# A change to a kernel

A Trainium2 kernel in raw Bass. Each change is traced through the code before it is run; then its result is given, and at the end why.

## The inputs

From the reference program:

~~~python
kernel_name = 'mk_gnn_ffn_d2_gnn_r16_5e4a3f'
~~~

The reference program's inputs, by name, type and shape:

~~~text
x: float32 [3125, 256]
src: int32 [53125]
dst: int32 [53125]
L0_gnn_Wl0: float32 [256, 512]
L0_gnn_bl0: float32 [512]
L0_gnn_Wr0: float32 [256, 512]
L0_gnn_gamma0: float32 [512]
L0_gnn_beta0: float32 [512]
L0_gnn_Wl1: float32 [512, 512]
L0_gnn_bl1: float32 [512]
L0_gnn_Wr1: float32 [512, 512]
L0_gnn_gamma1: float32 [512]
L0_gnn_beta1: float32 [512]
L0_gnn_Wl2: float32 [512, 256]
L0_gnn_bl2: float32 [256]
L0_gnn_Wr2: float32 [512, 256]
L0_gnn_gamma2: float32 [256]
L0_gnn_beta2: float32 [256]
L0_ffn_W_fx: float32 [256, 512]
L0_ffn_b_fx: float32 [512]
L0_ffn_W_x: float32 [256, 512]
L0_ffn_b_x: float32 [512]
L0_ffn_W_slice: float32 [64, 64]
L0_ffn_b_slice: float32 [64]
L0_ffn_W_q: float32 [64, 64]
L0_ffn_W_k: float32 [64, 64]
L0_ffn_W_v: float32 [64, 64]
L0_ffn_W_out: float32 [512, 256]
L0_ffn_b_out: float32 [256]
L0_ffn_temperature: float32 [1, 8, 1, 1]
L1_gnn_W1: float32 [256, 256]
L1_gnn_b1: float32 [256]
L1_gnn_W2: float32 [256, 256]
L1_gnn_b2: float32 [256]
L1_gnn_a: float32 [1]
L1_ffn_Wr: float32 [256, 8]
L1_ffn_br: float32 [8]
L1_ffn_ln_g: float32 [8, 256]
L1_ffn_ln_b: float32 [8, 256]
L1_ffn_W1: float32 [8, 256, 1024]
L1_ffn_b1: float32 [8, 1024]
L1_ffn_W2: float32 [8, 1024, 256]
L1_ffn_b2: float32 [8, 256]
~~~

## The kernel

This version passes the check below. Parts that the changes do not touch are left out, as marked.

~~~python
import concourse.bass as bass
from concourse import mybir
from contextlib import ExitStack, contextmanager
P = 128
N = 3125
EDGES = 53125
F = 256
HID = 512
T = -(-N // P)
TAIL = N - (T - 1) * P
BT = 5
NB = T // BT
BC = BT * P
HB = BC // 2
# ... lines 15 to 33 left out
ALU, ACT, AX = mybir.AluOpType, mybir.ActivationFunctionType, mybir.AxisListType
class Order:
    def __init__(self, eng, sem):
        self.eng, self.sem, self.base, self.n, self.turn, self.per = eng, sem, 0, 0, None, 0
    def mark(self, ins):
        ins.then_inc(self.sem, 1)
        self.n += 1
    def settle(self):
        if self.turn is None:
            self.eng.wait_ge(self.sem, self.base + self.n)
        else:
            self.eng.wait_ge(self.sem, self.turn * self.per + (self.base + self.n))
    @contextmanager
    def loop(self, count, per):
        self.base, self.n = self.base + self.n, 0
        with self.eng.Fori(0, count) as i:
            self.turn, self.per = i, per
            yield i
            assert self.n == per, (self.n, per)
        self.base, self.n, self.turn = self.base + count * per, 0, None
    @contextmanager
    def loop_from(self, first, end, per):
        self.base, self.n = self.base + self.n - first * per, 0
# ... lines 57 to 60 left out
        self.base, self.n, self.turn = self.base + end * per, 0, None
def build(nc, x, src, dst, w, out):
    ctx = ExitStack()
    with ctx:
# ... lines 65 to 70 left out
        def runs(ap, **k):
            return ap.rearrange("p (a b) -> p a b", **k)
# ... lines 73 to 81 left out
        harena = sb("harena", [P, 12864])
# ... lines 83 to 85 left out
        wr = sb("wr", [P, 2048])
        feat = sb("feat", [P, 4, BC])
        late = sb("late", [P, T * P])
        wxs = sb("wxs", [P, 2, HID])
        ident = sb("ident", [P, P])
        ident16 = sb("ident16", [P, P], fp16)
        ones = sb("ones", [P, P])
        ones16 = sb("ones16", [P, P], fp16)
# ... lines 94 to 103 left out
        amax = sb("amax", [P, T])
        sc = sb("sc", [P, 4])
        sc1 = sb("sc1", [1, 4])
        slice_bias = sb("slice_bias", [1, HID])
        chunk = [ring[:, :].bitcast(fp16)[:, q * BT * BC:(q + 1) * BT * BC].rearrange("p (s c) -> p s c", s=BT)
                 for q in range(NB)]
        chunk_flat = [ring[:, :].bitcast(fp16)[:, q * BT * BC:(q + 1) * BT * BC] for q in range(NB)]
        h16 = harena[:, :].bitcast(fp16)
# ... lines 112 to 116 left out
        ps = ctx.enter_context(nc.psum_tensor("ps", [P, 8, 512], fp32))
        ps16 = ps[:, :, :].bitcast(fp16)
# ... lines 119 to 146 left out
        urow = feat[:, 2:4, :].rearrange("p a b -> p (a b)").rearrange("p (t c) -> p t c", c=F)
        stage_rows = runs(harena[:, 6432:6432 + T * F], a=T)
# ... lines 149 to 162 left out
        weight_sum = late[:, 2600:2600 + HID]
        zero_row = harena[0:1, 9728:9728 + HID]
        wout = wl[0:DH, :].rearrange("p (h o) -> p h o", h=HEADS)
        wfx = wr[:, 0:1024].rearrange("p (d c) -> p d c", d=2)
        wconv = [wr[:, 1024 + k * 512:1536 + k * 512].rearrange("p (d c) -> p d c", d=2) for k in range(2)]
        bconv = [late[:, k * F:(k + 1) * F] for k in range(2)]
        slope = late[:, 512:513]
# ... lines 170 to 177 stand in the diff
        evec = late[:, 768:768 + 96]
        xn = runs(tarena[:, T * F:2 * T * F], a=T)
        got = [runs(tarena[:, k * T * F:(k + 1) * T * F], a=T) for k in range(2)]
        w1e = [ring[:, s * 4096:s * 4096 + 2048].rearrange("p (d h) -> p d h", d=2) for s in range(2)]
        w2e = [ring[:, s * 4096 + 2048:(s + 1) * 4096].rearrange("p (k o) -> p k o", k=EK) for s in range(2)]
        hT = [harena[:, s * 2048:(s + 1) * 2048].rearrange("p (k n) -> p k n", k=EK) for s in range(2)]
        xin = [runs(harena[:, 4096 + s * CT * F:4096 + (s + 1) * CT * F], a=CT) for s in range(2)]
        xeT = [runs(harena[:, 5120 + s * 2 * CAP:5120 + (s + 1) * 2 * CAP], a=2) for s in range(2)]
        yrow = [runs(harena[:, 6144 + s * CT * F:6144 + (s + 1) * CT * F], a=CT) for s in range(2)]
# ... lines 187 to 207 left out
        chunk_used = [sem(f"chunk_used{q}") for q in range(NB)]
        wr_in, wl_in, wr1_in, wl1_in, w2_in = map(sem, ("wr_in", "wl_in", "wr1_in", "wl1_in", "w2_in"))
        dve_order, pool_order = sem("dve_order"), sem("pool_order")
        ln_var, ln_std, bn_done = map(sem, ("ln_var", "ln_std", "bn_done"))
        sc_col, sc_row, sc_pow, sc_all, sc_ready = map(sem, ("scale_columns", "scale_across", "scale_power", "scale_spread", "scale_ready"))
        ad_ps, ad_sb = sem("ad_transposed"), sem("ad_copied")
        ad_out = [sem(f"ad_stored{s}") for s in range(2)]
        def fresh(tag, *names):
            return [sem(f"{tag}_{n}") for n in names]
        ent = [fresh(f"in{l}", "rows", "hi", "lo", "tps", "tcopied", "rps", "rdone") for l in range(3)] + [fresh("in3", "rows", "lo", "tps")]
        agg = [fresh(f"agg{l}", "mean", "ops", "odone") for l in range(3)]
        deg, degdone = fresh("agg0", "deg", "degdone")
        ffn_w, conv_w, moe_w = sem("ffn_weights_in"), sem("conv_weights_in"), sem("moe_weights_in")
# ... lines 221 to 228 stand in the diff
        e_in = [sem(f"chunk_rows_in{s}") for s in range(2)]
        w1_in = [sem(f"expert_W1_in{s}") for s in range(2)]
        w2e_in = [sem(f"expert_W2_in{s}") for s in range(2)]
        y_out = [sem(f"chunk_stored{s}") for s in range(2)]
        e_tps, e_xe, e_hps, e_gelu, e_yps, e_y = fresh("expert", "transposed", "inputs", "hidden", "gelus", "outputs", "rows_out")
        gathered = [sem(f"gathered{b}") for b in range(NB)]
        m_x, out_stored = fresh("moe", "x", "out_stored")
        block = ctx.enter_context(nc.Block())
        def nodes(b):
            return bass.ds(b * BC, BC)
        def two(ap):
            return ap.rearrange("p (h c) -> p h c", h=2)
        def three_stages(blocks, first, second, third, third_early=False):
            def turn(t, i):
                first(t, i)
                if third_early and (not isinstance(t, int) or t >= 2):
                    third(t - 2, (i - 2) % BT)
                if not isinstance(t, int) or t >= 1:
                    second(t - 1, (i - 1) % BT)
                if not third_early and (not isinstance(t, int) or t >= 2):
                    third(t - 2, (i - 2) % BT)
            for t in range(BT):
                turn(t, t)
            with blocks as b:
                for i in range(BT):
                    turn(b * BT + i, i)
            if third_early:
                third(T - 2, BT - 2)
            second(T - 1, BT - 1)
# ... lines 258 to 263 stand in the diff
        PASSES = [1, 2, 1]
        FIRST = [0, NB, 3 * NB, 4 * NB]
        @block.sync
        def _(sp):
            sp.wait_ge(filled, 2)
            cut = (P - 1) * EC
            for a, e in ((0, src), (1, dst)):
# ... lines 271 to 285 left out
            for c0 in range(0, SLOTS // P * F, AROW // 2):
                c1 = min(c0 + AROW // 2, SLOTS // P * F)
                sp.dma_start(tok_zero[:, c0:c1], zeros16.bitcast(fp32)[:, 0:c1 - c0]).then_inc(tok_zeroed, 16)
            with sp.Fori(0, NG // LOOK - 1) as i:
                for s in range(LOOK):
                    sp.wait_ge(compared, LOOK * i + (s + 1))
                    sp.dma_start(krow[:, s, :], key_rows[bass.ds(i * (LOOK * GE) + (s + LOOK) * GE, GE)].partition_broadcast(P)).then_inc(krow_in[s], 16)
            sp.wait_ge(scattered, NG * GQ * 16)
            def load_chunks(table, b, done):
                for q in range(NB):
                    sp.wait_ge(chunk_used[q], done)
                    sp.dma_start(chunk_flat[q], table[:, bass.ds(b, 1), q * BT * BC:(q + 1) * BT * BC].rearrange("p o e -> p (o e)")).then_inc(chunk_in[q], 16)
# ... lines 298 to 306 left out
            for q in range(NB):
                sp.wait_ge(chunk_used[q], FIRST[3] + 4 * NB + 1)
            sp.wait_ge(r_act, 2)
            for k0, k1, c0 in ((0, EK, 0), (EK, EK + 2, 64), (EK + 2, EV, 80)):
                sp.dma_start(evec_rows[:, :, k0:k1].rearrange("e p k -> p e k"),
                             evec[:, c0:c0 + EXPERTS * (k1 - k0)].rearrange("p (e k) -> p e k", e=EXPERTS), allow_slow_non_contiguous=True).then_inc(e_vec_out, 16)
# ... lines 313 to 351 left out
        def _(pool):
# ... lines 353 to 374 left out
            nc.gpsimd.tensor_copy(ident16[:, :], ident[:, :]).then_inc(consts_ready, 1)
# ... lines 376 to 392 left out
            pool.wait_ge(chunk_used[NB - 1], FIRST[3] + 1)
# ... lines 394 to 400 left out
            for k in range(2):
                pool.dma_start(wconv[k], w[f"L1_gnn_W{k + 1}"].rearrange("(d p) f -> p d f", p=P)).then_inc(conv_w, 16)
                pool.dma_start(bconv[k], w[f"L1_gnn_b{k + 1}"].partition_broadcast(P)).then_inc(conv_w, 16)
            pool.dma_start(slope, w["L1_gnn_a"].partition_broadcast(P)).then_inc(conv_w, 16)
# ... lines 405 to 410 left out
            with pool.Fori(0, NB) as b:
                for i in range(BT):
                    pool.wait_ge(f_sw, b * BT + (i + 1))
                    pool.wait_ge(f_sum, b * BT + (i + 1))
                    pool.nop(nofuse=True)
                    nc.gpsimd.tensor_tensor(weight_sum, weight_sum, sweight[:, i % 3, :], ALU.add).then_inc(f_sum, 1)
            pool.wait_ge(ffn_w, 16 * 7)
            nc.gpsimd.tensor_tensor(xrows[:, :, :], xrows[:, :, :], bout.unsqueeze(1).to_broadcast([P, T, F]), ALU.add).then_inc(f_bias, 1)
            rows, tps = conv[0:2]
            pool.wait_ge(c_h, NB)
            with pool.Fori(0, NB) as b:
                for i in range(BT):
# ... lines 423 to 429 stand in the diff
            pool.wait_ge(r_dve, 5)
            pool.wait_ge(tok_zeroed, 16 * 3)
            for t in range(T):
                for k in range(2):
                    nc.gpsimd.indirect_dma_start(out=tok_in, out_offset=bass.IndirectOffsetOnAxis(ap=slot_in[:, k, t:t + 1], axis=0),
                                                 in_=xn[:, t, :], in_offset=None).then_inc(tok_sorted, 16)
# ... lines 436 to 442 left out
        def _(act):
            def wait(s, value):
                act.wait_ge(s, value)
                if not isinstance(value, int):
                    act.nop(nofuse=True)
            act.sem_inc(ad_out[0], 16)
            act.sem_inc(ad_out[1], 16)
            act.sem_inc(ad_sb, 1)
            for l in range(3):
                act.sem_inc(ent[l][1], 1)
                act.sem_inc(ent[l][4], 1)
                act.sem_inc(ent[l][6], 1)
# ... lines 455 to 464 left out
            def ln_sqrt(k):
                wait(ln_var, k)
                nc.scalar.activation(ln_s[:, :], ln_r[:, :], ACT.Sqrt).then_inc(ln_std, 1)
            def bn_sqrt(k, n):
                wait(ln_var, k)
                nc.scalar.activation(bn_k[:, 1, 0:n], bn_k[:, 0, 0:n], ACT.Sqrt).then_inc(ln_std, 1)
            def products_done(l, b, fo, nfo):
                _, _, _, _, _, rps, rdone = ent[l]
                wait(rps, b * nfo + (fo + 2))
# ... lines 474 to 477 left out
            wait(vec_in, 16 * 9)
            wait(zeroed, 16 * (NB + 1))
            wait(tok_zeroed, 16 * 3)
            wait(fold_dve, 5)
            rows, hi, lo, tps, tcopied, rps, rdone = ent[0]
            hh, _ = halves(F)
            with act.Fori(0, NB) as b:
                for i in range(BT):
                    wait(rows, b * BT + (i + 1))
                    nc.scalar.activation(hh[:, bass.ds(b * BT + i, 1), :], urow[:, i:i + 1, :], ACT.Copy, scale=LN_SCALE).then_inc(hi, 1)
                wait(tps, b + 2)
                wait(rps, b * 4 + 1)
                nc.scalar.activation(feat[:, 0:2, :], ps[:, 0:4, :].rearrange("p (f k) c -> p f (k c)", f=2)[:, :, 0:BC], ACT.Copy).then_inc(tcopied, 1)
                for fo in range(4):
                    products_done(0, b, fo, 4)
            with act.Fori(0, NB) as b:
                for q in range(NB):
                    store, s = astore[q % 2], q % 2
                    wait(ad_out[s], b * (16 * (3 - s)) + 16 * (q // 2 + 1))
                    for i in range(BT):
                        n = q * BT + i
                        wait(ad_ps, b * (NB * BT) + (n + 1))
                        nc.scalar.activation(store[:, i, :], ps16[:, 6 + n % 2, 0:BC], ACT.Copy).then_inc(ad_sb, 1)
                    wait(ad_sb, b * (NB * BT) + ((q + 1) * BT + 1))
                    act.dma_start(ad[:, q, bass.ds(b * (BT * BC), BT * BC)], store.rearrange("p i c -> p (i c)")).then_inc(ad_out[s], 16)
            bn_sqrt(2, 4)
            for l in (1, 2):
                rows, hi, lo, tps, tcopied, rps, rdone = ent[l]
                nfo = DIMS[l][1]
                hh, _ = halves(HID)
                wait(bn_done, l)
                if l == 1:
                    wait(sc_ready, 1)
                with act.Fori(0, NB) as b:
                    wait(tps, b * BT + 1)
                    wait(rps, b * nfo + 1)
                    for f in range(4):
                        nc.scalar.activation(feat[:, f, :], tfeat[:, f, nodes(b)], ACT.Relu,
                                             bias=bn_k[:, 3, f:f + 1], scale=bn_k[:, 0, f:f + 1]).then_inc(rows, 1)
                    for i in range(BT):
                        wait(tps, b * BT + (i + 2))
                        t = bass.ds(b * BT + i, 1)
                        if l == 1:
                            nc.scalar.activation(hh[:, t, :], ps[:, i % 4:i % 4 + 1, :], ACT.Copy, scale=sc[:, 0:1]).then_inc(hi, 1)
                        else:
                            nc.scalar.activation(stage_rows[:, t, :], ps[:, i % 4:i % 4 + 1, 0:F], ACT.Copy).then_inc(hi, 1)
                    for fo in range(nfo):
                        products_done(l, b, fo, nfo)
                if l == 2:
                    hh, _ = halves(F)
                    wait(sc_ready, 2)
                    with act.Fori(0, T) as t:
                        nc.scalar.activation(hh[:, bass.ds(t, 1), :], stage_rows[:, bass.ds(t, 1), :], ACT.Copy, scale=sc[:, 0:1]).then_inc(tcopied, 1)
                bn_sqrt(2 + l, nfo)
            rows, lo, tps = ent[3]
            wait(bn_done, 3)
            with act.Fori(0, NB) as b:
                wait(tps, b * BT + 1)
                for f in range(2):
                    nc.scalar.activation(feat[:, f, :], tfeat[:, f, nodes(b)], ACT.Relu,
# ... lines 538 to 544 stand in the diff
                wait(tps, b * BT + (base + BT + i + 1))
                nc.scalar.activation(columns, ps[:, bank, 0:F].rearrange("p (f c) -> p f c", f=2), ACT.Copy).then_inc(tcp, 1)
            def f_copy(t, i):
                wait(f_tps, t + 1)
                nc.scalar.activation(feat[:, 0:2, i * P:(i + 1) * P], ps[:, 7, 0:F].rearrange("p (f c) -> p f c", f=2), ACT.Copy).then_inc(f_tcp, 1)
            def f_exps(t, i):
                wait(f_sub, t + 2)
                nc.scalar.activation(logit[:, i % 3, :], logit[:, i % 3, :], ACT.Exp).then_inc(f_exp, 1)
            def f_weights(t, i):
                wait(f_used, t + (BT + 1))
                nc.scalar.activation(tfeat[:, :, bass.ds(t * P, P)], ps[:, 2 + i % 2, :].rearrange("p (k c) -> p k c", k=4), ACT.Copy).then_inc(f_swc, 1)
            three_stages(act.Fori(1, NB), f_copy, f_exps, f_weights)
            wait(f_dve, 6)
            nc.scalar.activation(att, att, ACT.Exp, scale=DH ** -0.5).then_inc(f_act, 1)
            wait(f_swc, T + 2)
            with act.Fori(0, NB) as b:
                for i in range(BT):
# ... lines 562 to 586 stand in the diff
                    transposed_copy(b, i, r_tps, r_tcp, i % 2, feat[:, 0:2, i * P:(i + 1) * P])
            ln_sqrt(8)
            wait(r_dve, 1)
            nc.scalar.activation(gate2, gate2, ACT.Exp).then_inc(r_act, 1)
            wait(r_pe, 1)
            nc.scalar.activation(evec, ps[:, 6, 0:96], ACT.Copy).then_inc(r_act, 1)
            with act.Fori(0, CHUNKS // 2) as g:
                for s in range(2):
                    for k in range(EK):
                        wait(e_hps, g * (2 * EK) + (s * EK + k + 1))
                        nc.scalar.activation(hT[s][:, k, :], ps[:, k % 4, 0:CAP], ACT.Gelu, bias=evc[s][:, k:k + 1]).then_inc(e_gelu, 1)
        @block.vector
        def _(dve):
# ... lines 600 to 602 left out
            for s in (ent[0][2], ent[1][2], ent[2][2], ent[3][1], degdone):
                dve.sem_inc(s, 1)
            for l in range(3):
                dve.sem_inc(agg[l][0], 1)
                dve.sem_inc(agg[l][2], 1)
            def step(ins):
                o.mark(ins)
                o.settle()
# ... lines 611 to 630 left out
            V.reciprocal(rtemp[0:1, :], temp_row).then_inc(fold_dve, 1)
# ... lines 632 to 661 left out
            def normalized(dst_ap, t, rows=xrows):
                return V.tensor_scalar(dst_ap, rows[:, bass.ds(t, 1), :].rearrange("p o c -> p (o c)"), ln_mv[:, bass.ds(t, 1), 0], ln_r[:, bass.ds(t, 1)],
                                       ALU.subtract, ALU.mult)
            def half_scale(k, cols):
                V.tensor_reduce(sc[:, 2:3], amax[:, 0:cols], AX.X, ALU.max).then_inc(sc_col, 1)
                dve.wait_ge(sc_row, k)
                step(V.tensor_reduce(sc1[:, 0:1], ps[0:1, 7, 0:P], AX.X, ALU.max))
                step(V.tensor_scalar(sc1[:, 1:2], sc1[:, 0:1], 1e-30, None, ALU.max))
                V.tensor_scalar(sc1[:, 2:3].bitcast(i32), sc1[:, 1:2].bitcast(i32), 0x7F800000, None, ALU.bitwise_and).then_inc(sc_pow, 1)
                dve.wait_ge(sc_all, k)
                step(V.tensor_scalar(sc[:, 1:2], ps[:, 7, P:P + 1], 2.0 ** -13, None, ALU.mult))
                V.reciprocal(sc[:, 0:1], sc[:, 1:2]).then_inc(sc_ready, 1)
# ... lines 674 to 693 left out
            rows, hi, lo, tps, tcopied, rps, rdone = ent[0]
            hh, hl = halves(F)
# ... lines 696 to 709 left out
            for l in range(3):
# ... lines 711 to 757 left out
                V.tensor_tensor(bn_k[:, 3, 0:nfo], vec[l][:, 2, 0:nfo], bn_k[:, 1, 0:nfo], ALU.subtract).then_inc(bn_done, 1)
                if l == 0:
# ... lines 760 to 764 left out
                    rows, hi, lo, tps, tcopied, rps, rdone = ent[1]
                    hh, hl = halves(HID)
                    dve.wait_ge(sc_ready, 1)
                    for k, n in ((0, 3), (1, 2)):
                        dve.wait_ge(ad_out[k], 16 * (n * NB + 1))
                    with dve.Fori(0, NB) as b:
                        for i in range(BT):
                            dve.wait_ge(hi, b * BT + (i + 2))
                            t = bass.ds(b * BT + i, 1)
                            V.scalar_tensor_tensor(out=hl[:, t, :], in0=ps[:, i % 4:i % 4 + 1, :], scalar=sc[:, 0:1], in1=hh[:, t, :],
                                                   op0=ALU.mult, op1=ALU.subtract).then_inc(lo, 1)
                elif l == 1:
                    rows, hi, lo, tps, tcopied, rps, rdone = ent[2]
                    with dve.Fori(0, NB) as b:
                        for i in range(BT):
                            dve.wait_ge(hi, b * BT + (i + 2))
                            V.tensor_reduce(amax[:, bass.ds(b * BT + i, 1)], ps[:, i % 4, 0:F], AX.X, ALU.max,
                                            apply_absolute_value=True).then_inc(lo, 1)
                    dve.wait_ge(lo, T + 1)
                    half_scale(2, T)
                    hh, hl = halves(F)
                    dve.wait_ge(sc_ready, 2)
                    with dve.Fori(0, T) as t:
                        dve.wait_ge(tcopied, t + 2)
                        V.scalar_tensor_tensor(out=hl[:, bass.ds(t, 1), :], in0=stage_rows[:, bass.ds(t, 1), :], scalar=sc[:, 0:1],
                                               in1=hh[:, bass.ds(t, 1), :], op0=ALU.mult, op1=ALU.subtract).then_inc(lo, 1)
                else:
                    rows, lo, tps = ent[3]
                    with dve.Fori(0, NB) as b:
                        for i in range(BT):
                            dve.wait_ge(tps, b * BT + (i + 2))
                            t = bass.ds(b * BT + i, 1)
                            V.tensor_tensor(xrows[:, t, :], ps[:, i % 4:i % 4 + 1, 0:F], xrows[:, t, :], ALU.add).then_inc(lo, 1)
            H8 = "p (h g) -> p h g"
# ... lines 799 to 804 stand in the diff
            dve.wait_ge(chunk_used[NB - 1], FIRST[3] + 1)
            V.memset(zero_row, 0.0).then_inc(f_zero, 1)
            layernorm_stats(5)
            def f_normal(t, i):
                dve.wait_ge(f_used, t + 1)
                normalized(urow[:, i, :], t).then_inc(f_rows, 1)
            def f_shift(t, i):
# ... lines 812 to 814 left out
                step(V.tensor_reduce(hmax[:, s, :], logit[:, s, :].rearrange(H8, h=HEADS), AX.X, ALU.max))
                V.tensor_tensor(logit[:, s, :].rearrange(H8, h=HEADS), logit[:, s, :].rearrange(H8, h=HEADS),
                                hmax[:, s, :].unsqueeze(2).to_broadcast([P, HEADS, G]), ALU.subtract).then_inc(f_sub, 1)
# ... lines 818 to 835 left out
            V.reciprocal(rnorm, rnorm).then_inc(f_dve, 1)
# ... lines 837 to 846 left out
            V.tensor_tensor(a4, lg4, hmax[0:DH, 0, :].unsqueeze(2).to_broadcast([DH, HEADS, G]), ALU.subtract).then_inc(f_dve, 1)
            dve.wait_ge(f_act, 1)
            step(V.tensor_reduce(hsum[0:DH, 0, :], a4, AX.X, ALU.add))
            step(V.reciprocal(hrec[0:DH, 0, :], hsum[0:DH, 0, :]))
            V.tensor_tensor(a4, a4, hrec[0:DH, 0, :].unsqueeze(2).to_broadcast([DH, HEADS, G]), ALU.mult).then_inc(f_dve, 1)
# ... lines 852 to 857 left out
                half = slice(k * DH, (k + 1) * DH)
                V.tensor_copy(pmat[half, :, :].rearrange("p k o -> p (k o)"), ps[half, 3 + 2 * k:5 + 2 * k, :].rearrange("p k c -> p (k c)")).then_inc(f_dve, 1)
            dve.wait_ge(f_bias, 1)
            with dve.Fori(0, NB) as b:
                for i in range(BT):
                    dve.wait_ge(f_rps, b * BT + (BT + i + 1))
                    t = bass.ds(b * BT + i, 1)
# ... lines 865 to 912 stand in the diff
                            ins = V.scalar_tensor_tensor(out=zrows[:, i, :], in0=ps[:, i, 0:F], scalar=rdeg[:, i:i + 1], in1=bconv[c // 2],
                                                         op0=ALU.mult, op1=ALU.add)
                            if i < BT - 1:
                                o.mark(ins)
                        ins.then_inc(c_read, 1)
                        dve.wait_ge(c_read, b + (c * NB + 2))
                        if c == 3:
                            for i in range(BT):
                                o.mark(normalized(urows[:, i, :], b * BT + i))
                            o.settle()
                            step(V.tensor_tensor(zrows, zrows, urows, ALU.add))
# ... lines 924 to 929 stand in the diff
            dve.wait_ge(c_x, NB)
            layernorm_stats(7)
            with o.loop(NB, BT) as b:
                for i in range(BT + 2):
                    if i < BT:
                        dve.wait_ge(r_tps, b * BT + (i + 1))
                        normalized(urow[:, i, :], b * BT + i).then_inc(r_rows, 1)
                        o.mark(normalized(rows2[:, bass.ds(b * BT + i, 1), :].rearrange("p o c -> p (o c)"), b * BT + i))
                    if i >= 2:
                        dve.wait_ge(r_lg, b * BT + (i - 1))
                        V.tensor_copy(lgt[:, bass.ds(b * BT + i - 2, 1), :].rearrange("p o e -> p (o e)"), ps[:, 2 + i % 2, 0:EXPERTS]).then_inc(r_lgc, 1)
            o.settle()
            layernorm_stats(8, rows2)
            with dve.Fori(0, T) as t:
                normalized(xn[:, bass.ds(t, 1), :].rearrange("p o c -> p (o c)"), t, rows2).then_inc(e_xn, 1)
# ... lines 945 to 957 left out
            V.tensor_tensor(gate2, top2, top1, ALU.subtract).then_inc(r_dve, 1)
# ... lines 959 to 1031 left out
        def _(pe):
            M = nc.tensor.matmul
            pe.sem_inc(ent[3][2], 1)
            for l in range(3):
                pe.sem_inc(ent[l][3], 1)
                pe.sem_inc(ent[l][5], 1)
            for l in range(3):
                pe.sem_inc(agg[l][1], 1)
# ... lines 1040 to 1052 left out
            M(ps[:, 7, 0:HEADS], ones[0:1, :], rtemp[0:1, :], start=True, stop=True).then_inc(fold_pe, 1)
# ... lines 1054 to 1060 left out
            def products(l, b, nfi, nfo, weights):
                _, _, _, _, _, rps, rdone = ent[l]
# ... lines 1063 to 1070 left out
            rows, hi, lo, tps, tcopied, rps, rdone = ent[0]
            pe.wait_ge(wr_in, 16)
            pe.wait_ge(fold_dve, 5)
            with pe.Fori(0, NB) as b:
                pe.wait_ge(rows, b * BT + BT)
                pe.wait_ge(tcopied, b + 1)
                for i in range(BT):
                    for f in range(2):
                        c = i * P
                        ins = nc.tensor.transpose(ps[:, 2 * f + c // 512, c % 512:c % 512 + P], urow[:, i, f * P:(f + 1) * P], ident[:, :])
                ins.then_inc(tps, 1)
                pe.wait_ge(tcopied, b + 2)
                products(0, b, 2, 4, wr2)
            def aggregate(l, b, k, width, at_rows=None):
                n = b * PASSES[l] + (FIRST[l] + k)
                hh, hl = halves(width)
                pe.wait_ge(agg[l][0], b * (2 * PASSES[l]) + (2 * k + 1))
                if l == 0:
# ... lines 1089 to 1111 stand in the diff
                                    ins = M(ps[:, 2 * f + h, 0:HB], part[:, t, (2 * k + f) * P:(2 * k + f + 1) * P], chunk[q][:, s, h * HB:(h + 1) * HB],
                                            start=(t == 0 and part is hh), stop=(t == T - 1 and part is hl))
                    ins.then_inc(chunk_used[q], 1)
            def mean_products(l, b, nfi, nfo):
                mean, ops, odone = agg[l]
                pe.wait_ge(mean, (b + 1) * (2 * PASSES[l]) + 1)
                if l == 0:
                    pe.wait_ge(degdone, b + 2)
                    pe.wait_ge(ad_sb, (b + 1) * (NB * BT) + 1)
                for fo in range(nfo):
                    pe.wait_ge(odone, b * nfo + (fo if fo >= 2 else 1))
                    k = 4 + 2 * (fo % 2)
                    for h in range(2):
                        for d in range(nfi):
                            ins = M(ps[:, k + h, 0:HB], wl2[:, d, fo * P:(fo + 1) * P], feat[:, d, h * HB:(h + 1) * HB],
                                    start=(d == 0), stop=(d == nfi - 1))
                    ins.then_inc(ops, 1)
            def half_scale(k):
                pe.wait_ge(sc_col, k)
                M(ps[0:1, 7, 0:P], sc[:, 2:3], ident[:, :], start=True, stop=True).then_inc(sc_row, 1)
                pe.wait_ge(sc_pow, k)
                M(ps[:, 7, P:P + 1], ones[0:1, :], sc1[:, 2:3], start=True, stop=True).then_inc(sc_all, 1)
# ... lines 1134 to 1142 left out
            rows, hi, lo, tps, tcopied, rps, rdone = ent[1]
            pe.wait_ge(wr1_in, 16)
            pe.wait_ge(sc_ready, 1)
            with pe.Fori(0, NB) as b:
                pe.wait_ge(rows, b * 4 + 4)
                for i in range(BT):
                    pe.wait_ge(lo, b * BT + (2 if i == 4 else 1))
                    for f in range(4):
                        ins = nc.tensor.transpose(ps[:, i % 4, f * P:(f + 1) * P], feat[:, f, i * P:(i + 1) * P], ident[:, :])
                    ins.then_inc(tps, 1)
                products(1, b, 4, 4, wr2)
            pe.wait_ge(lo, T + 1)
# ... lines 1155 to 1160 left out
            rows, hi, lo, tps, tcopied, rps, rdone = ent[2]
# ... lines 1162 to 1176 left out
            rows, lo, tps = ent[3]
# ... lines 1178 to 1219 left out
            M(ps[0:DH, 6, :], ones[:, 0:DH], weight_sum, start=True, stop=True).then_inc(f_pe, 1)
# ... lines 1221 to 1249 left out
            for h in range(HEADS):
                c = (h // 2) * F
                ins = M(ps[:, 3 + 2 * (h % 2) + c // 512, c % 512:c % 512 + F], outT[:, (h // 2) * P:(h // 2 + 1) * P], wout[:, h, :], start=True, stop=True)
            ins.then_inc(f_pe, 1)
            pe.wait_ge(f_dve, 11)
            with pe.Fori(0, NB) as b:
                for i in range(BT):
                    pe.wait_ge(f_slot, b * BT + (i + 1))
                    pe.wait_ge(f_x, b * BT + (2 if i == 4 else 1))
                    for k in range(4):
                        ins = M(ps[:, i % 4, 0:F], feat[:, k, i * P:(i + 1) * P], pmat[:, k, :], start=(k == 0), stop=(k == 3))
                    ins.then_inc(f_rps, 1)
            def turned(b, i, rows, tps, tcp, base=0):
                pe.wait_ge(rows, b * BT + (base + i + 1))
                pe.wait_ge(tcp, b * BT + (base + max(i - 1, 0) + 1))
                for f in range(2):
# ... lines 1266 to 1290 stand in the diff
                        pe.wait_ge(chunk_in[q], b * 16 + 16 * (FIRST[3] + c * NB + 1))
                        for s in range(BT):
# ... lines 1293 to 1300 stand in the diff
            with pe.Fori(0, NB) as b:
                for i in range(BT + 1):
                    if i < BT:
                        turned(b, i, r_rows, r_tps, r_tcp)
                    if i >= 1:
                        j = i - 1
                        pe.wait_ge(r_tcp, b * BT + (j + 2))
                        pe.wait_ge(r_lgc, b * BT + (max(j - 1, 0) + 1))
                        for d in range(2):
                            M(ps[:, 2 + j % 2, 0:EXPERTS], feat[:, d, j * P:(j + 1) * P], wroute[:, d, :], start=(d == 0), stop=False)
                        M(ps[:, 2 + j % 2, 0:EXPERTS], ones[0:1, :], broute, start=False, stop=True).then_inc(r_lg, 1)
            nc.tensor.transpose(ps[:, 6, 0:96], evec_in, ident[0:96, 0:96]).then_inc(r_pe, 1)
            pe.wait_ge(r_dve, 2)
            flat = picked.rearrange("p t e -> p (t e)")
            M(ps[:, 4, 0:T * EXPERTS], tri[:, :], flat, start=True, stop=True)
            M(ps[:, 5, 0:T * EXPERTS], ones[:, :], flat, start=True, stop=True).then_inc(r_pe, 1)
# ... lines 1317 to 1324 left out
            def hidden(xe, gelu, wi, s):
                pe.wait_ge(w1_in[s], wi)
                pe.wait_ge(e_xe, xe)
                for k in range(EK):
                    if k >= 4:
                        pe.wait_ge(e_gelu, gelu + (k - 3))
# ... lines 1331 to 1333 left out
            def outputs(gelu, y, wi, s):
                pe.wait_ge(w2e_in[s], wi)
                pe.wait_ge(e_gelu, gelu)
# ... lines 1337 to 1371 left out
~~~

## The check

Each version is built for the chip and then run in the instruction-level simulator with its race detector on. The run must end, and the outputs must be finite and agree with the reference within bounds. A version can fail by a data race, a semaphore race, a deadlock, NaN or inf, wrong values, a read of memory that it has not written, or a refusal by the build. The simulator fills memory that was never written with NaN and refuses most reads of bytes that still belong to an earlier tile.

## Change 1, to the kernel above

~~~diff
--- before.py
+++ after.py
@@ -170,8 +170,12 @@
         rdeg = late[:, 520:520 + BT]
         rows2 = tarena[:, 0:T * F].rearrange("p (t c) -> p t c", t=T)
         zrows, negrows, urows = (runs(tarena[:, (T + k * BT) * F:(T + (k + 1) * BT) * F], a=BT) for k in range(3))
-        hh1 = h16[:, 0:T * (F + 2)].rearrange("p (t c) -> p t c", t=T)
-        hl1 = h16[:, T * (F + 2):T * (F + 2) + T * F].rearrange("p (t c) -> p t c", t=T)
+        conv_halves = []
+        for k in range(2):
+            c0 = k * T * (2 * F + 2)
+            conv_halves.append((runs(h16[:, c0:c0 + T * (F + 2)], a=T), runs(h16[:, c0 + T * (F + 2):c0 + T * (2 * F + 2)], a=T)))
+        wsquare = late[:, 530:532]
+        wnorm = late[:, 532:534]
         wroute = late[:, 600:600 + 2 * EXPERTS].rearrange("p (d e) -> p d e", d=2)
         broute = late[0:1, 616:616 + EXPERTS]
         evec_in = late[0:96, 640:640 + P]
@@ -221,8 +225,9 @@
         f_zero, f_rows, f_tps, f_tcp, f_lg, f_sub, f_exp, f_sw, f_used, f_swc = fresh(
             "ffn", "zeros", "rows", "transposed", "copied", "logits", "shifted", "exps", "weights", "weights_used", "weightsT_copied")
         f_pe, f_dve, f_act, f_bias, f_sum, f_slot, f_rps, f_x = fresh("ffn", "pe", "dve", "act", "bias_added", "weights_summed", "slots_filled", "out_rows", "x")
-        conv = fresh("conv_entry", "rows", "transposed", "copied", "products", "staged", "largest")
-        c_ones, c_hi, c_lo, c_read, c_max, c_h, c_x = fresh("conv", "ones", "hi", "lo", "sums_read", "largest", "hidden", "x")
+        conv = fresh("conv_entry", "rows", "transposed", "copied", "products", "hi", "lo")
+        c_ones, c_square, c_norm, c_sum, c_deg, c_hi, c_read, c_h, c_x = fresh(
+            "conv", "ones", "squares", "norms", "squares_summed", "degrees", "hi", "sums_read", "hidden", "x")
         r_rows, r_tps, r_tcp, r_lg, r_lgc = fresh("route", "rows", "transposed", "copied", "logits", "logits_copied")
         r_dve, r_pe, r_act, r_trash = fresh("route", "dve", "pe", "act", "trash")
         e_vec_out, tok_zeroed, e_xn, tok_sorted = fresh("expert", "vectors_stored", "rows_zeroed", "rows", "rows_sorted")
@@ -258,6 +263,8 @@
             if not third_early:
                 third(T - 2, BT - 2)
             third(T - 1, BT - 1)
+        def nothing(t, i):
+            pass
         def before(i):
             return 2 if i >= 1 else 1
         DIMS = [(2, 4), (4, 4), (4, 2)]
@@ -423,7 +430,7 @@
                     pool.wait_ge(tps, b * BT + (T + i + 1))
                     pool.nop(nofuse=True)
                     nc.gpsimd.tensor_copy(urow[:, i:i + 1, :], rows2[:, bass.ds(b * BT + i, 1), :]).then_inc(rows, 1)
-            pool.wait_ge(c_x, 1)
+            pool.wait_ge(c_x, NB)
             o.mark(nc.gpsimd.iota(trash_i, pattern=[[0, 1]], base=SLOTS, channel_multiplier=1))
             nc.gpsimd.iota(chunk_no_i, pattern=[[1, CHUNKS]], base=0, channel_multiplier=0).then_inc(r_trash, 1)
             pool.wait_ge(e_xn, T)
@@ -538,7 +545,7 @@
                                          bias=bn_k[:, 3, f:f + 1], scale=bn_k[:, 0, f:f + 1]).then_inc(rows, 1)
             act.sem_inc(f_tcp, 1)
             act.sem_inc(f_swc, 2)
-            for s in (conv[2], conv[4], r_tcp, e_gelu):
+            for s in (conv[2], r_tcp, e_gelu):
                 act.sem_inc(s, 1)
             ln_sqrt(5)
             def transposed_copy(b, i, tps, tcp, bank, columns, base=0):
@@ -562,25 +569,28 @@
                     wait(f_rps, b * BT + (i + 1))
                     nc.scalar.activation(feat[:, :, i * P:(i + 1) * P], tfeat[:, :, bass.ds(b * BC + i * P, P)], ACT.Copy).then_inc(f_slot, 1)
             ln_sqrt(6)
+            wait(c_sum, 1)
+            nc.scalar.activation(wnorm, ps[:, 7, 200:202], ACT.Sqrt, scale=float(F)).then_inc(c_norm, 1)
             def conv_rows(k):
-                _, tps, tcp, xps, stage, _ = conv
-                with act.Fori(0, NB) as b:
-                    for i in range(BT + 1):
-                        if i < BT:
-                            transposed_copy(b, i, tps, tcp, i % 2, feat[:, 0:2, i * P:(i + 1) * P], k * T)
-                        if i >= 1:
-                            wait(xps, b * BT + (k * T + i))
-                            nc.scalar.activation(stage_rows[:, bass.ds(b * BT + i - 1, 1), :], ps[:, 2 + (i - 1) % 2, 0:F].unsqueeze(1), ACT.Copy).then_inc(stage, 1)
+                _, tps, tcp, xps, hi, _ = conv
+                def copy(t, i):
+                    wait(tps, t + (k * T + BT + 1))
+                    nc.scalar.activation(feat[:, 0:2, i * P:(i + 1) * P], ps[:, i % 2, 0:F].rearrange("p (f c) -> p f c", f=2), ACT.Copy).then_inc(tcp, 1)
+                def high(t, i):
+                    wait(xps, t + (k * T + 1))
+                    nc.scalar.activation(conv_halves[0][0][:, bass.ds(t, 1), 0:F], ps[:, 2 + i % 2, 0:F].unsqueeze(1), ACT.Copy, scale=sc[:, 0:1]).then_inc(hi, 1)
+                wait(sc_ready, 3 + k)
+                three_stages(act.Fori(1, NB), copy, high, nothing)
             for c in range(4):
+                if c == 0:
+                    wait(c_ones, 2)
                 if c % 2 == 0:
                     conv_rows(c // 2)
-                wait(sc_ready, 3 + c)
-                if c == 0:
-                    wait(c_ones, 1)
-                else:
-                    wait(chunk_used[NB - 1], FIRST[3] + c * NB + 1)
-                with act.Fori(0, T) as t:
-                    nc.scalar.activation(hh1[:, bass.ds(t, 1), 0:F], stage_rows[:, bass.ds(t, 1), :], ACT.Copy, scale=sc[:, 0:1]).then_inc(c_hi, 1)
+                    with act.Fori(0, NB) as b:
+                        wait(c_deg, b + (c // 2 * NB + 1))
+                        for i in range(BT):
+                            nc.scalar.activation(conv_halves[1][0][:, bass.ds(b * BT + i, 1), 0:F], ps[:, i, 0:F].unsqueeze(1),
+                                                 ACT.Copy, scale=rdeg[:, i:i + 1]).then_inc(c_hi, 1)
             ln_sqrt(7)
             with act.Fori(0, NB) as b:
                 for i in range(BT):
@@ -799,6 +809,7 @@
             dve.sem_inc(f_sub, 1)
             dve.sem_inc(f_x, 1)
             dve.sem_inc(c_read, 1)
+            dve.sem_inc(conv[5], 1)
             dve.sem_inc(r_lgc, 1)
             dve.sem_inc(e_y, 2)
             dve.wait_ge(ent[3][1], T + 1)
@@ -865,48 +876,55 @@
                     V.tensor_tensor(xrows[:, t, :], ps[:, i % 4:i % 4 + 1, 0:F], xrows[:, t, :], ALU.add).then_inc(f_x, 1)
             dve.wait_ge(f_x, T + 1)
             layernorm_stats(6)
-            V.memset(hh1[:, :, F:F + 2], 1.0).then_inc(c_ones, 1)
-            def conv_largest(k, b, i):
-                dve.wait_ge(conv[4], b * BT + (k * T + i + 2))
-                V.tensor_reduce(amax[:, bass.ds(b * BT + i, 1)], stage_rows[:, bass.ds(b * BT + i, 1), :].rearrange("p o c -> p (o c)"), AX.X, ALU.max,
-                                apply_absolute_value=True).then_inc(conv[5], 1)
-            with dve.Fori(0, NB) as b:
-                for i in range(BT + 2):
-                    if i < BT:
-                        dve.wait_ge(conv[1], b * BT + (i + 1))
-                        normalized(urow[:, i, :], b * BT + i).then_inc(conv[0], 1)
-                    if i >= 2:
-                        conv_largest(0, b, i - 2)
+            for hh, _ in conv_halves:
+                V.memset(hh[:, :, F:F + 2], 1.0).then_inc(c_ones, 1)
             dve.wait_ge(conv_w, 16 * 5)
+            for k in range(2):
+                V.scalar_tensor_tensor(out=late[:, 1024:1536], in0=wr[:, 1024 + k * 512:1536 + k * 512], scalar=1.0, in1=wr[:, 1024 + k * 512:1536 + k * 512],
+                                       op0=ALU.mult, op1=ALU.mult, accum_out=wsquare[:, k:k + 1]).then_inc(c_square, 1)
+                dve.wait_ge(c_square, k + 1)
+            dve.wait_ge(c_norm, 1)
+            step(V.tensor_copy(amax[:, 0:1], wnorm[:, 0:1]))
+            half_scale(3, 1)
+            def conv_normal(t, i):
+                dve.wait_ge(conv[1], t + 1)
+                normalized(urow[:, i, :], t).then_inc(conv[0], 1)
+            def conv_low(k):
+                hh, hl = conv_halves[0]
+                def low(t, i):
+                    dve.wait_ge(conv[4], t + (k * T + 1))
+                    V.scalar_tensor_tensor(out=hl[:, bass.ds(t, 1), :], in0=ps[:, 2 + i % 2, 0:F].unsqueeze(1), scalar=sc[:, 0:1],
+                                           in1=hh[:, bass.ds(t, 1), 0:F], op0=ALU.mult, op1=ALU.subtract).then_inc(conv[5], 1)
+                return low
+            dve.wait_ge(sc_ready, 3)
+            three_stages(dve.Fori(1, NB), conv_normal, nothing, conv_low(0))
             for c in range(4):
                 if c == 2:
-                    with dve.Fori(0, NB) as b:
-                        for i in range(BT):
-                            conv_largest(1, b, i)
-                if c % 2 == 0:
-                    dve.wait_ge(conv[5], T * (c // 2 + 1))
-                else:
-                    dve.wait_ge(c_max, NB * (c // 2 + 1))
-                half_scale(3 + c, T)
-                dve.wait_ge(sc_ready, 3 + c)
-                with dve.Fori(0, T) as t:
-                    dve.wait_ge(c_hi, t + (c * T + 1))
-                    V.scalar_tensor_tensor(out=hl1[:, bass.ds(t, 1), :], in0=stage_rows[:, bass.ds(t, 1), :], scalar=sc[:, 0:1],
-                                           in1=hh1[:, bass.ds(t, 1), 0:F], op0=ALU.mult, op1=ALU.subtract).then_inc(c_lo, 1)
-                with o.loop(NB, {0: 6, 1: 8, 2: 6, 3: 15}[c]) as b:
+                    o.settle()
+                    step(V.tensor_scalar(amax[:, :], amax[:, :], wnorm[:, 1:2], None, ALU.mult))
+                    half_scale(4, T)
+                    dve.wait_ge(sc_ready, 4)
+                    three_stages(dve.Fori(1, NB), nothing, nothing, conv_low(1))
+                with o.loop(NB, {0: 5, 1: 9, 2: 5, 3: 15}[c]) as b:
                     blk = bass.ds(b * BT, BT)
                     dve.wait_ge(chunk_used[NB - 1], b + (FIRST[3] + c * NB + 2))
                     step(V.tensor_scalar(rdeg, ps[:, 0:BT, F], 1.0, None, ALU.max))
-                    step(V.reciprocal(rdeg, rdeg))
                     if c % 2 == 0:
+                        dve.nop(nofuse=True)
+                        V.reciprocal(rdeg, rdeg).then_inc(c_deg, 1)
+                        dve.wait_ge(c_deg, b + (c // 2 * NB + 1))
+                    else:
+                        step(V.reciprocal(rdeg, rdeg))
+                    if c % 2 == 0:
+                        hh, hl = conv_halves[1]
                         for i in range(BT):
-                            ins = V.tensor_scalar(stage_rows[:, bass.ds(b * BT + i, 1), :].rearrange("p o c -> p (o c)"), ps[:, i, 0:F],
-                                                  rdeg[:, i:i + 1], sc[:, 1:2], ALU.mult, ALU.mult)
+                            dve.wait_ge(c_hi, b * BT + (c // 2 * T + i + 1))
+                            t = bass.ds(b * BT + i, 1)
+                            ins = V.scalar_tensor_tensor(out=hl[:, t, :], in0=ps[:, i, 0:F].unsqueeze(1), scalar=rdeg[:, i:i + 1], in1=hh[:, t, 0:F],
+                                                         op0=ALU.mult, op1=ALU.subtract)
                             if i < BT - 1:
                                 o.mark(ins)
                         ins.then_inc(c_read, 1)
-                        dve.wait_ge(c_read, b + (c * NB + 2))
-                        V.tensor_reduce(amax[:, blk], stage_rows[:, blk, :], AX.X, ALU.max, apply_absolute_value=True).then_inc(c_max, 1)
                     else:
                         step(V.tensor_scalar(rdeg, rdeg, sc[:, 1:2], None, ALU.mult))
                         for i in range(BT):
@@ -924,6 +942,8 @@
                         step(V.tensor_scalar(negrows, zrows, 0.0, slope, ALU.min, ALU.mult))
                         if c == 1:
                             V.scalar_tensor_tensor(out=rows2[:, blk, :], in0=zrows, scalar=0.0, in1=negrows, op0=ALU.max, op1=ALU.add).then_inc(c_h, 1)
+                            dve.wait_ge(c_h, b + 1)
+                            o.mark(V.tensor_reduce(amax[:, blk], rows2[:, blk, :], AX.X, ALU.max, apply_absolute_value=True))
                         else:
                             step(V.scalar_tensor_tensor(out=zrows, in0=zrows, scalar=0.0, in1=negrows, op0=ALU.max, op1=ALU.add))
                             V.tensor_tensor(xrows[:, blk, :], xrows[:, blk, :], zrows, ALU.add).then_inc(c_x, 1)
@@ -1089,23 +1109,19 @@
                     pe.wait_ge(agg[0][2], b * 4 + 1)
                 for q in range(NB):
                     pe.wait_ge(chunk_in[q], n * 16 + 16)
-                    if l == 0:
-                        for i in range(BT):
-                            m = q * BT + i
-                            pe.wait_ge(ad_sb, b * (NB * BT) + (m if m >= 2 else 1))
-                            for s in range(BT):
-                                ins = nc.tensor.transpose(ps16[:, 6 + m % 2, s * P:(s + 1) * P], chunk[q][:, s, i * P:(i + 1) * P], ident16[:, :])
-                            ins.then_inc(ad_ps, 1)
-                        if q == 0:
-                            pe.wait_ge(degdone, b + 1)
-                        for s in range(BT):
-                            for h in range(2):
-                                ins = M(ps[:, 4 + h, 0:HB], ones16[:, :], chunk[q][:, s, h * HB:(h + 1) * HB],
-                                        start=(q == 0 and s == 0), stop=(q == NB - 1 and s == BT - 1))
-                        if q == NB - 1:
-                            ins.then_inc(deg, 1)
                     for s in range(BT):
                         t = q * BT + s
+                        if l == 0:
+                            pe.wait_ge(ad_sb, b * (NB * BT) + (t if t >= 2 else 1))
+                            for j in range(BT):
+                                ins = nc.tensor.transpose(ps16[:, 6 + t % 2, j * P:(j + 1) * P], chunk[q][:, j, s * P:(s + 1) * P], ident16[:, :])
+                            ins.then_inc(ad_ps, 1)
+                            if t == 0:
+                                pe.wait_ge(degdone, b + 1)
+                            for h in range(2):
+                                ins = M(ps[:, 4 + h, 0:HB], ones16[:, :], chunk[q][:, s, h * HB:(h + 1) * HB], start=(t == 0), stop=(t == T - 1))
+                            if t == T - 1:
+                                ins.then_inc(deg, 1)
                         for f in range(2):
                             for part in (hh, hl):
                                 for h in range(2):
@@ -1266,25 +1282,29 @@
                     ins = nc.tensor.transpose(ps[:, i % 2, f * P:(f + 1) * P], urow[:, i, f * P:(f + 1) * P], ident[:, :])
                 ins.then_inc(tps, 1)
             def conv_rows(k):
-                rows, tps, tcp, xps, stage, _ = conv
-                with pe.Fori(0, NB) as b:
-                    for i in range(BT + 1):
-                        if i < BT:
-                            turned(b, i, rows, tps, tcp, k * T)
-                        if i >= 1:
-                            j = i - 1
-                            pe.wait_ge(tcp, b * BT + (k * T + j + 2))
-                            pe.wait_ge(stage, b * BT + (k * T + max(j - 1, 0) + 1))
-                            for d in range(2):
-                                ins = M(ps[:, 2 + j % 2, 0:F], feat[:, d, j * P:(j + 1) * P], wconv[k][:, d, :], start=(d == 0), stop=(d == 1))
-                            ins.then_inc(xps, 1)
+                rows, tps, tcp, xps, _, lo = conv
+                def turn(t, i):
+                    pe.wait_ge(rows, t + (k * T + 1))
+                    pe.wait_ge(tcp, t + (k * T + 2 - before(i)))
+                    for f in range(2):
+                        ins = nc.tensor.transpose(ps[:, i % 2, f * P:(f + 1) * P], urow[:, i, f * P:(f + 1) * P], ident[:, :])
+                    ins.then_inc(tps, 1)
+                def product(t, i):
+                    pe.wait_ge(tcp, t + (k * T + 2))
+                    pe.wait_ge(lo, t + (k * T + 2 - before(i)))
+                    for d in range(2):
+                        ins = M(ps[:, 2 + i % 2, 0:F], feat[:, d, i * P:(i + 1) * P], wconv[k][:, d, :], start=(d == 0), stop=(d == 1))
+                    ins.then_inc(xps, 1)
+                three_stages(pe.Fori(1, NB), turn, product, nothing)
             pe.wait_ge(f_x, T + 1)
-            pe.wait_ge(conv_w, 16 * 5)
+            pe.wait_ge(c_square, 2)
+            M(ps[:, 7, 200:202], ones[:, :], wsquare, start=True, stop=True).then_inc(c_sum, 1)
             for c in range(4):
+                hh, hl = conv_halves[c % 2]
                 if c % 2 == 0:
+                    half_scale(3 + c // 2)
                     conv_rows(c // 2)
-                half_scale(3 + c)
-                pe.wait_ge(c_lo, (c + 1) * T)
+                    pe.wait_ge(conv[5], (c // 2 + 1) * T + 1)
                 with pe.Fori(0, NB) as b:
                     pe.wait_ge(c_read, b + (c * NB + 1))
                     for q in range(NB):
@@ -1293,8 +1313,8 @@
                             t = q * BT + s
                             for i in range(BT):
                                 lhs = chunk[q][:, s, i * P:(i + 1) * P]
-                                M(ps[:, i, 0:F + 1], lhs, hh1[:, t, 0:F + 1], start=(t == 0), stop=False)
-                                ins = M(ps[:, i, 0:F], lhs, hl1[:, t, :], start=False, stop=(t == T - 1))
+                                M(ps[:, i, 0:F + 1], lhs, hh[:, t, 0:F + 1], start=(t == 0), stop=False)
+                                ins = M(ps[:, i, 0:F], lhs, hl[:, t, :], start=False, stop=(t == T - 1))
                         ins.then_inc(chunk_used[q], 1)
             pe.wait_ge(moe_w, 16 * 5)
             pe.wait_ge(c_read, 4 * NB + 1)
~~~

### Trace

1. Hunks in order.
 - Views: `hh1/hl1` become `conv_halves` (two hi/lo pairs in `harena`). `wsquare` and `wnorm` are new at `late[530:534]`.
 - Semaphores: `conv[4]` is now hi and `conv[5]` lo. `c_square, c_norm, c_sum, c_deg` are new; `c_lo, c_max` are gone.
 - Helper `nothing`. Pool waits `c_x` to NB instead of 1.
 - ACT: `conv[4]` seed dropped, a Sqrt from bank 7, staged `conv_rows`, and a hi write per aggregated block.
 - DVE: `conv[5]` seed, weight squares, two `half_scale` calls instead of four, lo writes, `amax` from `rows2`.
 - PE: layer 0 aggregate interleaved per tile; conv products staged; norm matmul into `ps[:, 7, 200:202]`.

2. Space. One pair is 25*514 = 12850 fp16, so two are 25700, against 12864*2 = 25728. Pair 1 starts at fp16 12850, which is 4-byte aligned. It covers the old `stage_rows` and `zero_row` ranges. Is either live? The ones memset follows `dve.wait_ge(f_x, T + 1)`, and every `f_x` follows an `f_rps` that PE issues after its FFN matmuls. The convolution no longer uses `stage_rows`. The late columns 530..533 miss `rdeg` (520..524), `slope` (512) and `wroute` (600). Scratch `late[1024:1536]` misses every printed late view live here; views in the omitted lines cannot be judged.

3. Layer 0 aggregate. Old `m = q*BT+i` equals new `t = q*BT+s`. The output is `ps16[:, 6 + t % 2, j*P...]` from `chunk[q][:, j, s*P...]`, the same block transpose. Waits: t=0 and 1 need 25b+1, which is the seed plus all earlier copies. t=2 needs 25b+2, so the copy of t=0 is done. t=24 needs 25b+24, so t=22 is copied. The degree sum starts at t=0 after `degdone` and stops at t=24, in banks 4 and 5. Features use banks 0..3 and transposes 6 and 7. By the Trainium skill's PSUM page, a first_mm clears bits only in its own bank, so interleaving leaves the open groups intact. `deg` fires on the h=1 matmul of t=24. ACT's copies need only `ad_ps` and its stores, so no cycle appears.

4. Weight norms. DVE waits `conv_w` 80, then squares `wr[1024:1536]` and `wr[1536:2048]` with `accum_out=wsquare[:, k:k+1]`. It waits `c_square` k+1 between them, so the shared scratch is ordered. PE lost its `conv_w` wait, but `pe.wait_ge(c_square, 2)` follows DVE's wait on it, so `wconv` is ordered too. The sum goes to bank 7, ACT reads it after `c_sum`, and DVE reads `wnorm` after `c_norm`. Could PE's next bank 7 write meet ACT's read? `half_scale(3)` waits `sc_col` 3, which DVE raises only after `c_norm`. Both operands start at partition 0. That the accumulator adds is what the code relies on; the Trainium skill does not give its operation for this instruction.

5. Is the scale safe? A normalized row has length at most 16. The printed value is sqrt(256*sum w²), a Cauchy bound on each product. The power-of-two mask and 2^-13 put scaled values below 2^14, within fp16. A mean over neighbours keeps that bound, so pair 1 reuses the scale. Pass c=1 multiplies by `rdeg*sc[:,1:2]` and undoes it once. For c=2, `amax*wnorm[:,1]` bounds by max|h|*16*||W||. A loose bound costs a few bits of a hi/lo pair with bits to spare.

6. `conv_rows`, k=0. Seeds: `tcp` 1, `lo` 1, `tps` 5 (the old `base + BT + i + 1` agrees), hi 0 and xps 0.
 - turn(0): rows≥1, tcp≥1. turn(1): tcp≥1. turn(2): tcp≥2, so copy(0) is done and bank 0 free. turn(5), i=0: tcp≥6, so copy(4) of bank 0 is done.
 - product(0): tcp≥2, lo≥1. product(2): lo≥2, so low(0) is done. product(5): lo≥6, so low(4) of bank 2 is done. product(24): tcp≥26, lo≥24.
 - high(t) waits xps≥t+1; low(t) waits hi≥t+1. Both read one bank, in order.
 Is there a cycle at the block edge? PE product(5) comes after turn(6) and needs low(4). DVE runs low(4) right after normal(6), and normal(6) needs only tps≥7, transpose 1. low(4) needs high(4), which needs product(4), earlier on PE. It moves.

7. Feat reuse: copy(t) overwrites slot i after transpose t. PE issued product(t-5) before that, and the Trainium skill's TensorE page says matmuls complete in program order. `urow` is reused only after `tps` t+1, seed 5 included.

8. k=1. Pool writes rows after `c_h` NB and tps≥26+i. PE's first transposes into bank 0 wait rows≥26, so they follow every DVE read of pass c=1. turn(0): tcp≥26; product(0): lo≥26; the counts agree. PE leaves with conv[5]≥51 = 1+50. Pair 0 was last read in c=0, so overwriting it is safe. Pool raises rows only for k=1 and DVE only for k=0, ordered through `c_h`.

9. Aggregated block, c=0, b=0. DVE waits chunk_used, reads the counts, settles, and the reciprocal raises `c_deg` to 1. ACT waits 1, reads bank i with `rdeg`, and writes hi of pair 1, raising `c_hi` to i+1. DVE waits that count before reading bank i, while ACT is in a later bank. Bank collision: none. The last DVE read raises `c_read` to 2, and PE block 1 waits 2. Is the `rdeg` rewrite at b=1 ordered with ACT and with the final DVE read? PE waited `c_read`, and DVE waits the resulting `chunk_used`; both are. At b=4 `c_read` is 6, and PE c=1 waits 1*5+1 = 6, with all pair 1 writes behind it. c=2 waits `c_deg` 6.. and `c_hi` 26.., matching the c//2 terms.

10. Ones columns. ACT waits `c_ones` 2 before any hi write, and hi then lo lead to PE's wait, so both memsets are ordered. PE reads 0:F+1, all written.

11. Order counts. Even passes: one step plus four marks = 5. c=1: three steps, four marks, negrows, the reduce = 9. c=3: 3+4+5+1+1+1 = 15. All assertions hold. The c=1 reduce waits `c_h` b+1, hence reads finished `rows2`. At c=2 `o.settle()` runs outside the loop with the full base, before `amax` is scaled. PE's `half_scale(4)` precedes its rows, as DVE's and ACT's waits require.

12. Pool's later `c_x` wait has its fifth increment from DVE pass 3, which waits on nothing of that iota in the printed lines. Two more semaphores are made; the total cannot be formed from the page.

13. Weighing. No printed access is unordered and no count disagrees. The riskiest new access is ACT and DVE both reading the aggregate banks and `rdeg`. It is closed by `c_deg` before ACT's reads, by `dve.wait_ge(c_hi, ...)` before DVE reads each bank's sums, and by `c_read` after them. What remains is the accumulator's operation and the unseen late views. The forecast is a pass.

Verdict before the run: it passes the check (chance of passing: 82 in 100).

### Result

The version passed the check.

## Why change 1 passed

A near version failed with a data race:

~~~text
RaceCondition: Single-core race (core 0)
WRITE(harena) without proper synchronization with prior op READ(harena) which is PE instruction #10445, but this WRITE is only synchronized with PE instructions through #10415.
Prior Instruction I-9023 :  PE Matmult out=[dt.float32@ps_set+2048:[[4096, 128], [1, 256]]] in=[dt.float16@harena_set+19812:[[25728, 128], [1, 256]], dt.float16@ring_set+1792:[[16384, 128], [1, 128]]] start_tensor_calc=False stop_tensor_calc=False tile_size=(128, 128) tile_position=(0, 0) 
Current Instruction I-919 :  PL Iota wait:S[conv_x]>=1 out=[dt.int32@harena_set+9920:[[12864, 128], [1, 1]]] pattern=[[0, 1]] base=8192 channel_multiplier=1  update:S[pool_order]++1
~~~

From that version to this one:

~~~diff
--- before.py
+++ after.py
@@ -431,5 +431,5 @@
                     pool.nop(nofuse=True)
                     nc.gpsimd.tensor_copy(urow[:, i:i + 1, :], rows2[:, bass.ds(b * BT + i, 1), :]).then_inc(rows, 1)
-            pool.wait_ge(c_x, 1)
+            pool.wait_ge(c_x, NB)
             o.mark(nc.gpsimd.iota(trash_i, pattern=[[0, 1]], base=SLOTS, channel_multiplier=1))
             nc.gpsimd.iota(chunk_no_i, pattern=[[1, CHUNKS]], base=0, channel_multiplier=0).then_inc(r_trash, 1)
~~~

The weak point is Pool's early write into `harena`. The change makes odd passes read `conv_halves[1]`: fp16 12850 to 25700, with its lo part from 12850 + 6450 = 19300. The near version's message shows the Iota output at fp32 word 9920, which is fp16 19840. It also shows a PE matmul reading fp16 19812 to 20067, the lo tile t=2 (19300 + 512).

With `pool.wait_ge(c_x, 1)` the iota needs only block 0 of pass c=3, while PE reads the same lo tiles again for blocks 1 to 4. That matches the message: PE #10445 read against synchronization through #10415.

`pool.wait_ge(c_x, NB)` needs the fifth `c_x`. DVE raises it in block 4, after `chunk_used[NB - 1]` reaches 4 + (FIRST[3] + 3*NB + 2), so PE's last lo read is complete.

In the earlier kernel `hh1` and `hl1` ended at fp16 12850. Word 9920 lay in `stage_rows`, whose pass-3 reads end before PE's pass-3 blocks begin, so a count of 1 was enough. The deciding rule, from the message, is that a write must be ordered after every earlier read of its bytes.

On a chip. No chip run of this version is shown, and a pass in the simulator leaves that open.

The trace in hindsight. The forecast was right. The order and semaphore counts in steps 3, 6, 8, 9 and 11 recount correctly. The gap is step 12: it treats the later `c_x` wait only as a possible hang and never asks which bytes the iota overwrites. Step 2 lists `stage_rows` and `zero_row` as covered but not Pool's scratch, and step 13 ranks the `rdeg` and bank reads above it. The definition of `trash_i` is in left-out lines; its place appears only in the message. Steps 2 and 13 leave unseen `late` views open, step 4 leaves the accumulator open, and step 6 takes the `tps` seed of 5 from the wait formulas. The pass settles these for the simulator only.

To carry over. When a change makes a buffer grow over bytes another engine later uses as scratch, recheck that writer's wait against the last block that reads the new range, not the first.
